# A change to a kernel

A Trainium2 kernel in raw Bass. Each change is traced through the code before it is run; then its result is given, and at the end why.

## The inputs

From the reference program:

~~~python
kernel_name = 'mk_adaln_d2_jaxref_r8_b175e1'
~~~

The reference program's inputs, by name, type and shape:

~~~text
L0_attn_x: float32 [16, 256, 128]
L0_attn_Wq: float32 [128, 128]
L0_attn_bq: float32 [128]
L0_attn_Wk: float32 [128, 128]
L0_attn_bk: float32 [128]
L0_attn_Wv: float32 [128, 128]
L0_attn_bv: float32 [128]
L0_attn_Wo: float32 [128, 128]
L0_attn_bo: float32 [128]
L0_attn_scale: float32 [1]
L0_ffn_router_weight: float32 [32, 128]
L0_ffn_e_score_bias: float32 [32]
L0_ffn_gate_up_proj: float32 [32, 128, 128]
L0_ffn_down_proj: float32 [32, 128, 64]
L0_ffn_shared_gate_w: float32 [128, 128]
L0_ffn_shared_up_w: float32 [128, 128]
L0_ffn_shared_down_w: float32 [128, 128]
L0_c: float32 [16, 128]
L0_wmod: float32 [128, 768]
L1_attn_qkv_w: float32 [384, 128]
L1_attn_qkv_b: float32 [384]
L1_attn_out_w: float32 [128, 128]
L1_attn_out_b: float32 [128]
L1_attn_gate_w: float32 [128, 128]
L1_attn_gate_b: float32 [128]
L1_attn_pos_bias: float32 [38, 16]
L1_attn_scale_embed: float32 [38, 8]
L1_attn_if_gain: float32 [16]
L1_ffn_Wr: float32 [128, 8]
L1_ffn_br: float32 [8]
L1_ffn_W1: float32 [8, 128, 128]
L1_ffn_b1: float32 [8, 128]
L1_ffn_W2: float32 [8, 128, 128]
L1_ffn_b2: float32 [8, 128]
L1_c: float32 [16, 128]
L1_wmod: float32 [128, 768]
~~~

## The kernel

This version passes the check below. Parts that the changes do not touch are left out, as marked.

~~~python
from contextlib import ExitStack
import numpy as np
import concourse.bass as bass
from concourse import mybir
ALU = mybir.AluOpType
ACT = mybir.ActivationFunctionType
AX_X = mybir.AxisListType.X
F32 = mybir.dt.float32
BF16 = mybir.dt.bfloat16
P = 128
B, L, D = 16, 256, 128
T = B * L
NT = T // P
TB = L // P
H, HD = 16, 8
HJ, HG = 4, 4
E0, I0, TOP_K = 32, 64, 6
PAIRS = E0 // 2
E1 = 8
CAP = T // E1
MT = 512
OFFSETS = sorted(set(range(33)) | {48, 64, 96, 128, 192})
NO = len(OFFSETS)
# ... lines 24 to 29 left out
class Count:
    def __init__(self, base=0):
        self.base, self.n = base, 0
    def up(self, k=1):
        self.n += k
        return k
    def now(self):
        return self.base + self.n
def shape_constants():
# ... lines 39 to 48 left out
    pair = np.zeros((96, PAIRS, P), np.float32)
    one = np.zeros((96, E1 + 1, P), np.float32)
    for part in range(3):
        for e in range(E0):
            pair[32 * part + e, e // 2, 64 * (e % 2):64 * (e % 2) + 64] = 1
# ... lines 54 to 56 left out
    return {
# ... lines 58 to 62 left out
        "c_pair": pair,
        "c_one": one,
        "c_upto": np.triu(np.ones((P, P), np.float32)),
        "c_headsum": np.pad(np.kron(np.eye(H, dtype=np.float32), np.ones((HD, 1), np.float32)),
                            ((0, 0), (3 * H, 3 * H))),
    }
def build(nc, t, out):
    ctx = ExitStack()
    with ctx:
        def sb(name, shape, dt=F32):
            return ctx.enter_context(nc.sbuf_tensor(name, shape, dt))
        def sem(name):
            return ctx.enter_context(nc.semaphore(name))
        ps = ctx.enter_context(nc.psum_tensor("ps", [P, 8, 512], F32))
        s = {}
        s["ident"] = sb("ident", [P, P])
        s["identb"] = sb("identb", [P, P], BF16)
        s["x"] = sb("x", [P, NT, D])
        s["modT"] = sb("modT", [P, 2, 6, B])
        s["pm5"] = sb("pm5", [P, TB * 2])
        s["eps"] = sb("eps", [P, TB * 2])
        load_stream(nc, s, t, ps, sb, sem)
        attention0(nc, s, t, ps)
        experts0(nc, s, t, ps)
        attention1(nc, s, t, ps)
        experts1(nc, s, t, ps)
        store_stream(nc, s, out)
def load_stream(nc, s, t, ps, sb, sem):
    x, modT = s["x"], s["modT"]
    with ExitStack() as ctx:
        cT = ctx.enter_context(nc.sbuf_tensor("ls_cT", [P, 2, B], F32))
        sT = ctx.enter_context(nc.sbuf_tensor("ls_sT", [P, 2, B], F32))
        wm = ctx.enter_context(nc.sbuf_tensor("ls_wm", [P, 2, 6 * D], F32))
        g1 = ctx.enter_context(nc.sbuf_tensor("ls_g1", [P, 2, 2, B], F32))
        g2 = ctx.enter_context(nc.sbuf_tensor("ls_g2", [P, 2, 2, B], F32))
        loaded = ctx.enter_context(nc.semaphore("ls_loaded"))
        silu_done = ctx.enter_context(nc.semaphore("ls_silu"))
        mod_done = ctx.enter_context(nc.semaphore("ls_mod"))
        dve = ctx.enter_context(nc.semaphore("ls_dve"))
        block = ctx.enter_context(nc.Block())
        @block.sync
        def _(sp):
            sp.dma_start(cT[:], t["cT"]).then_inc(loaded, 16)
            sp.dma_start(wm[:], t["wmod"]).then_inc(loaded, 16)
            sp.dma_start(s["ident"][:], t["c_ident"]).then_inc(loaded, 16)
            sp.dma_start(x[:], t["L0_attn_x"].rearrange("b (k p) d -> p (b k) d", p=P)).then_inc(loaded, 16)
        @block.scalar
        def _(act):
            act.wait_ge(loaded, 64)
            nc.scalar.activation(sT[:], cT[:], ACT.Silu).then_inc(silu_done, 1)
        @block.tensor
        def _(pe):
            pe.wait_ge(silu_done, 1)
# ... lines 116 to 119 left out
            mm.then_inc(mod_done, 1)
        @block.vector
        def _(v):
            c = Count()
            v.wait_ge(loaded, 64)
            nc.vector.tensor_copy(s["identb"][:], s["ident"][:]).then_inc(dve, c.up())
            nc.vector.memset(s["pm5"][:], -0.5).then_inc(dve, c.up())
            nc.vector.memset(s["eps"][:], EPS).then_inc(dve, c.up())
            v.wait_ge(mod_done, 1)
            for layer in range(2):
                nc.vector.tensor_copy(modT[:, layer], ps[:, layer, 0:6 * B].rearrange("p (j b) -> p j b", b=B)
                                      ).then_inc(dve, c.up())
            v.wait_ge(dve, c.now())
            for layer in range(2):
                scales, gates = modT[:, layer, 1:6:3, :], modT[:, layer, 2:6:3, :]
                nc.vector.tensor_scalar(scales, scales, 1.0, None, ALU.add).then_inc(dve, c.up())
                nc.vector.tensor_scalar(g1[:, layer], gates, 0.0, 2.0, ALU.is_ge, ALU.mult).then_inc(dve, c.up())
                nc.vector.tensor_scalar(g2[:, layer], gates, -1.0, None, ALU.mult).then_inc(dve, c.up())
                v.wait_ge(dve, c.now())
                nc.vector.tensor_tensor(g2[:, layer], g2[:, layer], gates, ALU.max).then_inc(dve, c.up())
                v.wait_ge(dve, c.now())
                nc.vector.tensor_scalar(g2[:, layer], g2[:, layer], 0.25, None, ALU.max).then_inc(dve, c.up())
                v.wait_ge(dve, c.now())
                nc.vector.scalar_tensor_tensor(gates, g1[:, layer], -1.0, g2[:, layer], ALU.add, ALU.mult
                                               ).then_inc(dve, c.up())
                v.wait_ge(dve, c.now())
# ... lines 146 to 150 left out
def hold(eng, sem, per, b, n):
    if per * b.k + n > 0:
        eng.wait_ge(sem, b.x * per + n)
def pipeline(eng, first, last, start, end, body, turns=3):
    passes = (end - start) // turns
    for k in range(first, start):
        body(Batch(k, k))
    with eng.Fori(0, passes) as i:
        for r in range(turns):
            body(Batch(i * turns + (start + r), start + r))
    for k in range(start + passes * turns, last):
        body(Batch(k, k))
def attention0(nc, s, t, ps):
    x, modT, ident, identb = s["x"], s["modT"], s["ident"], s["identb"]
# ... lines 165 to 168 left out
    with ExitStack() as ctx:
        def sb(name, shape, dt=F32):
            return ctx.enter_context(nc.sbuf_tensor("a0_" + name, shape, dt))
        def sem(name):
            return ctx.enter_context(nc.semaphore("a0_" + name))
# ... lines 174 to 176 left out
        scale = sb("scale", [P, 1])
# ... lines 178 to 183 left out
        stat, mv, rstd = sb("stat", [P, TB, 6]), sb("mv", [P, TB, 2]), sb("rstd", [P, TB])
        y = sb("y", [P, TB, D])
        hT = sb("hT", [P, L])
# ... lines 187 to 198 left out
        yo = sb("yo", [P, L])
        unit = sb("unit", [P, 1])
        parts_d = nc.dram_tensor("a0_parts_d", [2 * 3, P, L], BF16).ap()
        nparts_d = nc.dram_tensor("a0_nparts_d", [H, 3, L], BF16).ap()
        loaded, cleared, masks_done = sem("loaded"), sem("cleared"), sem("masks_done")
        stats_done, rstd_done, y_done = sem("stats_done"), sem("rstd_done"), sem("y_done")
        a_full, a_read = sem("a_full"), sem("a_read")
# ... lines 206 to 210 left out
        c_full, exp_done = sem("c_full"), sem("exp_done")
        pv_done, o_read = sem("pv_done"), sem("o_read")
# ... lines 213 to 220 left out
        def run(eng, order):
            ahead = {"D": -1, "C": 0, "M": 1, "N": 2, "S": 2, "A": 3, "L": 4}
            def body(b):
                for stage, step in order:
                    c = b + ahead[stage]
                    if 0 <= c.k < B:
                        step(c)
            pipeline(eng, -4, B + 1, 2, B - 4, body)
# ... lines 229 to 257 left out
        def _(pool):
            nc.gpsimd.memset(unit[:], 1.0).then_inc(cleared, 1)
            pool.wait_ge(cleared, 2)
            def rstd_of(b):
                pool.wait_ge(stats_done, b.x + 1)
                nc.gpsimd.tensor_tensor(rstd[:], mv[:, :, 1], s["eps"][:, 0:TB], ALU.add).then_inc(rstd_done, 1)
                pool.wait_ge(rstd_done, b.x * 2 + 1)
                nc.gpsimd.tensor_tensor(rstd[:], rstd[:], s["pm5"][:, 0:TB], ALU.pow).then_inc(rstd_done, 1)
# ... lines 266 to 283 left out
        def _(act):
            def modulate(b):
                hold(act, a_full, A_STEPS, b, 1)
                nc.scalar.activation(hT[:], ps[:, 6, 0:L], ACT.Identity, bias=sa[:], scale=ca[:]).then_inc(a_read, 1)
# ... lines 288 to 300 left out
                def step(b):
                    act.wait_ge(pv_done, b.x * HG + 2 * a + 2)
                    hold(act, d_full, D_STEPS, b, -3)
                    nc.scalar.activation(o[:, 2 * a:2 * a + 2], ps[:, 4 + a].rearrange("p (g n) -> p g n", n=L),
                                         ACT.Copy).then_inc(o_read, 1)
# ... lines 306 to 319 left out
        def _(pe):
# ... lines 321 to 379 left out
            def outputs(g):
                def step(b):
# ... lines 382 to 386 left out
                    for j in range(HJ):
                        h = HG * j + g
                        oo = ps[32 * j:32 * j + 32, 4 + g // 2, (g % 2) * L:(g % 2 + 1) * L]
                        nc.tensor.matmul(oo, vv[:, b.k % 3, 0, h, :], pr[:, g % 2, j, 0:L], start=True, stop=False,
                                         skip_group_check=True, tile_position=(0, 32 * j))
# ... lines 392 to 396 left out
            def turn_tokens(b):
                hold(pe, a_read, A_STEPS, b, 0)
                pe.wait_ge(y_done, b.x + 1)
                for k in range(TB):
                    mm = nc.tensor.transpose(ps[:, 6, k * P:(k + 1) * P], y[:, k, :], ident[:])
                mm.then_inc(a_full, 1)
# ... lines 403 to 437 left out
            def turn_back(b):
                pe.wait_ge(d_read, b.x * D_STEPS + 4)
                for k in range(TB):
                    mm = nc.tensor.transpose(ps[:, 7, k * P:(k + 1) * P], yo[:, k * P:(k + 1) * P], ident[:])
                mm.then_inc(d_full, 1)
# ... lines 443 to 453 left out
        def _(v):
# ... lines 455 to 464 left out
            def statistics(b):
# ... lines 466 to 474 left out
                n.then_inc(stats_done, 1)
            def normalise(b):
                v.wait_ge(rstd_done, b.x * 2 + 2)
                for k in range(TB):
                    n = nc.vector.tensor_scalar(y[:, k, :], x[:, bass.ds(b.x * TB + k, 1), :].rearrange("p a d -> p (a d)"),
                                                mv[:, k, 0:1], rstd[:, k:k + 1], ALU.subtract, ALU.mult)
                n.then_inc(y_done, 1)
            def rotate(which):
                def step(b):
                    cs, sn = ((cosq, sinq), (cosk, sink))[which]
                    if which == 0:
                        hold(v, split, 1, b, 0)
                    v.wait_ge(a_full, b.x * A_STEPS + 2 + which)
                    nc.vector.scalar_tensor_tensor(ra[:, which, :], ps[:, 6, 0:L], bcol[:, 2 * which:2 * which + 1],
                                                   cs[:], ALU.add, ALU.mult).then_inc(rotated, 1)
                    nc.vector.scalar_tensor_tensor(rb[:, which, :], ps[:, 6, L:2 * L],
                                                   bcol[:, 2 * which + 1:2 * which + 2], sn[:],
                                                   ALU.add, ALU.mult).then_inc(a_read, 1)
                return step
            def values(b):
                v.wait_ge(a_full, b.x * A_STEPS + 4)
# ... lines 496 to 499 left out
                n.then_inc(a_read, 1)
            def maxima(g, n):
                def step(b):
                    v.wait_ge(m_full, b.x * UN + 3 * g + n + 1)
                    bank = ps[:, (3 * g + n) % 2]
                    if n < 2:
                        dst, src = nmax[:, b.k % 3, 1, 2 * n:2 * n + 2, g], bank.rearrange("p (j n) -> p j n", j=2)
                    else:
                        dst, src = nmax[:, b.k % 3, 0, :, g], bank.rearrange("p (j n) -> p j n", j=HJ)
                    nc.vector.tensor_reduce(dst, src, AX_X, ALU.max, negate=True).then_inc(m_read, 1)
# ... lines 510 to 513 left out
            def split_max(b):
                v.wait_ge(nT_read, b.x + 1)
                hold(v, nstored, 16, b, 0)
                nc.vector.tensor_copy(nparts[:, 0], nT[:, 0]).then_inc(nsplit, 1)
                v.wait_ge(nsplit, b.x * 4 + 1)
                nc.vector.tensor_tensor(nT[:, 1], nT[:, 0], nparts[:, 0], ALU.subtract).then_inc(nsplit, 1)
# ... lines 520 to 522 left out
                hold(v, nspread, 16, b, 0)
                nc.vector.tensor_tensor(nparts[:, 2], nT[:, 1], nparts[:, 1], ALU.subtract).then_inc(nsplit, 1)
            def divide(k):
                def step(b):
                    oT = ps[:, 7].rearrange("p (g j r) -> p g j r", g=HG, j=HJ)
                    v.wait_ge(d_full, b.x * D_STEPS + 1 + k)
                    nc.vector.reciprocal(rden[:, k], oT[:, :, :, HD]).then_inc(dve_d, 1)
                    if k == 0:
                        nc.vector.tensor_copy(ga[:, 0:1], modT[:, 0, 2, bass.ds(b.x, 1)])
                        nc.vector.tensor_copy(ga[:, 1:2], gabo[:, bass.ds(b.x, 1)])
                    v.wait_ge(dve_d, b.x * TB + k + 1)
                    nc.vector.tensor_tensor(on[:, k].rearrange("p j g d -> p g j d"), oT[:, :, :, 0:HD],
                                            rden[:, k].unsqueeze(3).to_broadcast([P, HG, HJ, HD]), ALU.mult
                                            ).then_inc(d_read, 1)
                return step
            def residual(b):
                v.wait_ge(d_full, b.x * D_STEPS + 5)
                xs = x[:, bass.ds(b.x * TB, TB), :]
                nc.vector.tensor_tensor(xs, xs, ps[:, 7, 0:L].rearrange("p (k d) -> p k d", d=D), ALU.add
                                        ).then_inc(d_read, 1)
            run(v, [("M", maxima(2, 0)), ("M", maxima(2, 1)), ("M", maxima(2, 2)), ("S", values),
                    ("M", maxima(3, 0)), ("D", divide(0)), ("M", maxima(3, 1)), ("M", maxima(3, 2)),
                    ("D", divide(1)), ("A", rotate(0)), ("N", maxima(0, 0)), ("A", rotate(1)),
                    ("M", take_max), ("M", split_max), ("N", maxima(0, 1)), ("N", maxima(0, 2)), ("N", maxima(1, 0)),
                    ("L", statistics), ("N", maxima(1, 1)), ("D", residual), ("N", maxima(1, 2)),
                    ("L", normalise)])
def experts0(nc, s, t, ps):
    x, modT, ident = s["x"], s["modT"], s["ident"]
    NI, K, UNITS = T // MT, MT // P, PAIRS + 1
    HALVES = MT // L
    with ExitStack() as ctx:
        def sb(name, shape, dt=F32):
            return ctx.enter_context(nc.sbuf_tensor("e0_" + name, shape, dt))
        def sem(name):
            return ctx.enter_context(nc.semaphore("e0_" + name))
        wg, wu, wd = sb("wg", [P, UNITS, P]), sb("wu", [P, UNITS, P]), sb("wd", [P, UNITS, D])
        wr = sb("wr", [P, E0])
        bias = sb("bias", [P, E0])
# ... lines 561 to 587 stand in the diff
                sp.dma_start(dst[:], t[name]).then_inc(loaded, 16)
# ... lines 589 to 692 stand in the diff
                v.wait_ge(dve, c.now())
                nc.vector.tensor_tensor(rw[:], ex[:], den[:].unsqueeze(2).to_broadcast(wide), ALU.mult
                                        ).then_inc(dve, c.up())
# ... lines 696 to 753 stand in the diff
    HALVES = MT // L
    with ExitStack() as ctx:
        def sb(name, shape, dt=F32):
            return ctx.enter_context(nc.sbuf_tensor("e1_" + name, shape, dt))
        def sem(name):
            return ctx.enter_context(nc.semaphore("e1_" + name))
        w1, w2 = sb("w1", [P, E1, D]), sb("w2", [P, E1, D])
        b1, b2 = sb("b1", [P, E1]), sb("b2", [E1, D])
        wr, br = sb("wr", [P, E1]), sb("br", [P, E1])
        rank = sb("rank", [P, E1])
        onef, one = sb("onef", [96, E1 + 1, P]), sb("one", [96, E1 + 1, P], BF16)
        uptof, upto, ones = sb("uptof", [P, P]), sb("upto", [P, P], BF16), sb("ones", [P, P], BF16)
        gb, cb, sbb = sb("gb", [P, HALVES]), sb("cb", [P, HALVES]), sb("sb", [P, HALVES])
        stat, mv, rstd = sb("stat", [P, K, 6]), sb("mv", [P, K, 2]), sb("rstd", [P, K])
        y, hT, hg = sb("y", [P, K, D]), sb("hT", [P, MT]), sb("hg", [P, MT])
        lg, mx, den = sb("lg", [P, K, E1]), sb("mx", [P, K]), sb("den", [P, K])
        ex, oh, wt = sb("ex", [P, K, E1]), sb("oh", [P, K, E1]), sb("wt", [P, K, E1])
        gate = sb("gate", [P, K])
        ohb = sb("ohb", [P, K, E1], BF16)
        before = sb("before", [P, K + 1, E1])
        beforeb = sb("beforeb", [P, K, E1], BF16)
        rest, c3, wT = sb("rest", [E1, 2, MT]), sb("c3", [96, MT], BF16), sb("wT", [E1, MT])
        r, hm = sb("r", [P, 2, MT]), sb("hm", [P, 2, MT])
        yo = sb("yo", [P, MT])
        loaded = sem("loaded")
        stats_done, rstd_done, y_done, mod_done = sem("stats_done"), sem("rstd_done"), sem("y_done"), sem("mod_done")
        small_full, small_free = sem("small_full"), sem("small_free")
        logits_done, exp_done, chosen, w_done = sem("logits"), sem("exp"), sem("chosen"), sem("w_done")
        counted, split_done = sem("counted"), sem("split")
        sum_full, hg_done = sem("sum_full"), sem("hg_done")
        unit_full, relu_done, hidden_done = sem("unit_full"), sem("relu_done"), sem("hidden_done")
        down_done = sem("down_done")
        out_read, dve, setup = sem("out_read"), sem("dve"), sem("setup")
        block = ctx.enter_context(nc.Block())
        DVE, SMALL = 25, 4
        @block.sync
        def _(sp):
            for dst, name in ((w1, "e1_w1"), (w2, "e1_w2"), (b1, "e1_b1"), (b2, "L1_ffn_b2"), (wr, "L1_ffn_Wr"),
                              (onef, "c_one"), (uptof, "c_upto")):
                sp.dma_start(dst[:], t[name]).then_inc(loaded, 16)
            sp.dma_start(br[:], t["L1_ffn_br"].partition_broadcast(P)).then_inc(loaded, 16)
        @block.gpsimd
        def _(pool):
            with pool.Fori(0, NI) as i:
                pool.wait_ge(stats_done, i + 1)
                nc.gpsimd.tensor_tensor(rstd[:], mv[:, :, 1], s["eps"][:, 0:K], ALU.add).then_inc(rstd_done, 1)
                pool.wait_ge(rstd_done, i * 2 + 1)
                nc.gpsimd.tensor_tensor(rstd[:], rstd[:], s["pm5"][:, 0:K], ALU.pow).then_inc(rstd_done, 1)
        @block.scalar
        def _(act):
            with act.Fori(0, NI) as i:
                act.wait_ge(mod_done, i + 1)
                act.wait_ge(small_full, i * SMALL + 1)
                for k in range(HALVES):
                    a = nc.scalar.activation(hT[:, k * L:(k + 1) * L], ps[:, 1, k * L:(k + 1) * L], ACT.Identity,
                                             bias=sbb[:, k:k + 1], scale=cb[:, k:k + 1])
                a.then_inc(small_free, 1)
                act.wait_ge(logits_done, i + 1)
                nc.scalar.activation(ex[:], ex[:], ACT.Exp).then_inc(exp_done, 1)
                for u in range(E1):
                    act.wait_ge(unit_full, i * E1 + u + 1)
                    if u >= 2:
                        act.wait_ge(hidden_done, i * E1 + u - 1)
                    nc.scalar.activation(r[:, u % 2], ps[:, 2 + u % 2], ACT.Relu, bias=b1[:, u:u + 1]
                                         ).then_inc(relu_done, 1)
                act.wait_ge(down_done, (i + 1) * E1)
                for k in range(HALVES):
                    a = nc.scalar.activation(yo[:, k * L:(k + 1) * L], ps[:, 0, k * L:(k + 1) * L], ACT.Copy,
                                             scale=gb[:, k:k + 1])
                a.then_inc(out_read, 1)
        @block.tensor
        def _(pe):
            pe.wait_ge(setup, 1)
            with pe.Fori(0, NI) as i:
                pe.wait_ge(small_free, i * SMALL + 1)
                pe.wait_ge(y_done, i + 1)
                for k in range(K):
                    mm = nc.tensor.transpose(ps[:, 1, k * P:(k + 1) * P], y[:, k, :], ident[:])
                mm.then_inc(small_full, 1)
                pe.wait_ge(small_free, i * SMALL + 2)
                for k in range(K):
                    mm = nc.tensor.matmul(ps[:, 1, k * E1:(k + 1) * E1], hT[:, k * P:(k + 1) * P], wr[:],
                                          start=True, stop=True)
                mm.then_inc(small_full, 1)
                pe.wait_ge(chosen, i + 1)
# ... lines 839 to 868 left out
        def _(v):
# ... lines 870 to 879 left out
            with v.Fori(0, NI) as i:
# ... lines 881 to 897 left out
                wide = [P, K, E1]
# ... lines 899 to 964 left out
                xs = x[:, bass.ds(i * K, K), :]
# ... lines 966 to 968 left out
def attention1(nc, s, t, ps):
    x, modT, ident = s["x"], s["modT"], s["ident"]
    UNITS = [list(range(a, min(a + 4, NO))) for a in range(0, NO, 4)]
# ... lines 972 to 976 left out
    W = NO * H
    WK = -(-W // 64) * 64
    INV = float(1.0 / np.sqrt(np.float32(HD)))
    assert NU % 2 == 0
    with ExitStack() as ctx:
        def sb(name, shape, dt=F32):
            return ctx.enter_context(nc.sbuf_tensor("a1_" + name, shape, dt))
        def sem(name):
            return ctx.enter_context(nc.semaphore("a1_" + name))
# ... lines 986 to 997 left out
        stat, mv, rstd = sb("stat", [P, TB, 6]), sb("mv", [P, TB, 2]), sb("rstd", [P, TB])
        y, hT = sb("y", [P, TB, D]), sb("hT", [P, L])
# ... lines 1000 to 1006 left out
        lg = sb("lg", [P, TB * W])
        mx, den = sb("mx", [P, TB, H]), sb("den", [P, TB, H])
# ... lines 1009 to 1012 left out
        yo = sb("yo", [P, L])
        loaded, setup = sem("loaded"), sem("setup")
        stats_done, rstd_done, y_done = sem("stats_done"), sem("rstd_done"), sem("y_done")
        a_full, a_read = sem("a_full"), sem("a_read")
# ... lines 1017 to 1023 left out
        exp_done = sem("exp_done")
# ... lines 1025 to 1030 left out
        A, G, DD = 3, 3, 2
# ... lines 1032 to 1044 left out
        def run(eng, order):
            ahead = {"D": -1, "V": 0, "R": 0, "Q": 1, "A": 2, "N": 2}
            def body(b):
                for stage, step in order:
                    c = b + ahead[stage]
                    if 0 <= c.k < B:
                        step(c)
            pipeline(eng, -2, B + 1, 1, B - 2, body)
# ... lines 1053 to 1059 left out
        def _(pool):
# ... lines 1061 to 1064 left out
            def rstd_of(b):
                pool.wait_ge(stats_done, b.x + 1)
                nc.gpsimd.tensor_tensor(rstd[:], mv[:, :, 1], s["eps"][:, 0:TB], ALU.add).then_inc(rstd_done, 1)
                pool.wait_ge(rstd_done, b.x * 2 + 1)
                nc.gpsimd.tensor_tensor(rstd[:], rstd[:], s["pm5"][:, 0:TB], ALU.pow).then_inc(rstd_done, 1)
# ... lines 1070 to 1097 left out
        def _(act):
            act.wait_ge(setup, 2)
            def modulate(b):
                act.wait_ge(a_full, b.x * A + 1)
                nc.scalar.activation(hT[:], ps[:, 7, 0:L], ACT.Identity, bias=sa[:], scale=ca[:]).then_inc(a_read, 1)
# ... lines 1103 to 1118 left out
            def factors(n):
                def step(b):
                    cols = slice(512 * n, min(512 * n + 512, TB * W))
                    act.wait_ge(g_full, b.x * G + n + 1)
                    hold(act, qk_read, 1, b, 0)
                    nc.scalar.activation(g[:, cols], ps[:, 7, 0:cols.stop - cols.start], ACT.Identity,
                                         bias=inv[:], scale=INV).then_inc(g_read, 1)
                return step
            def exps(u):
                def step(b):
                    act.wait_ge(shifted, b.x + 1)
                    rows = slice(UNITS[u][0] * H, (UNITS[u][-1] + 1) * H)
                    nc.scalar.activation(pe8[:, :, rows, :],
                                         lg[:].rearrange("p (k w) -> p k w", k=TB)[:, :, rows].unsqueeze(3)
                                         .to_broadcast([P, TB, len(UNITS[u]) * H, HD]), ACT.Exp).then_inc(exp_done, 1)
# ... lines 1134 to 1145 left out
            def turn_tokens(b):
                hold(pe, d_read, DD, b + -2, 0)
                hold(pe, g_read, G, b, 0)
                hold(pe, a_read, A, b, 0)
                pe.wait_ge(y_done, b.x + 1)
                for k in range(TB):
                    mm = nc.tensor.transpose(ps[:, 7, k * P:(k + 1) * P], y[:, k, :], ident[:])
                mm.then_inc(a_full, 1)
# ... lines 1154 to 1219 left out
            def turn_back(b):
                pe.wait_ge(d_read, b.x * DD + 1)
                for k in range(TB):
                    mm = nc.tensor.transpose(ps[:, 7, k * P:(k + 1) * P], yo[:, k * P:(k + 1) * P], ident[:])
                mm.then_inc(d_full, 1)
            run(pe, [("V", turn_exps(0)), ("V", turn_exps(1)), ("Q", head_sums(2)), ("V", turn_exps(2)),
                     ("Q", head_sums(7)), ("V", turn_exps(3)), ("Q", head_sums(3)), ("V", turn_exps(4)),
                     ("D", project_out), ("Q", head_sums(4)), ("V", turn_exps(5)), ("D", turn_back),
# ... lines 1228 to 1245 left out
            def statistics(b):
                for k in range(TB):
                    nc.vector.bn_stats(stat[:, k, :], x[:, bass.ds(b.x * TB + k, 1), :].rearrange("p a d -> p (a d)")
                                       ).then_inc(dve_a, 1)
            def moments(b):
                v.wait_ge(dve_a, b.x * TB + TB)
                hold(v, a_read, A, b, 0)
                nc.vector.tensor_copy(ca[:], modT[:, 1, 1, bass.ds(b.x, 1)])
                nc.vector.tensor_copy(sa[:], modT[:, 1, 0, bass.ds(b.x, 1)])
                for k in range(TB):
                    n = nc.vector.bn_aggr(mv[:, k, :], stat[:, k, :])
                n.then_inc(stats_done, 1)
            def normalise(b):
                v.wait_ge(rstd_done, b.x * 2 + 2)
                for k in range(TB):
                    n = nc.vector.tensor_scalar(y[:, k, :], x[:, bass.ds(b.x * TB + k, 1), :].rearrange("p a d -> p (a d)"),
                                                mv[:, k, 0:1], rstd[:, k:k + 1], ALU.subtract, ALU.mult)
                n.then_inc(y_done, 1)
# ... lines 1264 to 1322 left out
            def gated(b):
                v.wait_ge(added, b.x * (NU + 1) + NU + 1)
                nc.vector.tensor_copy(ga[:, 0:1], modT[:, 1, 2, bass.ds(b.x, 1)])
                nc.vector.tensor_copy(ga[:, 1:2], gabo[:, bass.ds(b.x, 1)])
                v.wait_ge(r_read, b.x + 1)
                nc.vector.tensor_tensor(og[:], acc[:, b.k % 3, 0], gs[:, b.k % 3], ALU.mult).then_inc(og_done, 1)
            def residual(b):
                v.wait_ge(d_full, b.x * DD + 2)
                xs = x[:, bass.ds(b.x * TB, TB), :]
                nc.vector.tensor_tensor(xs, xs, ps[:, 7, 0:L].rearrange("p (k d) -> p k d", d=D), ALU.add
                                        ).then_inc(d_read, 1)
# ... lines 1334 to 1340 left out
def store_stream(nc, s, out):
    with nc.semaphore("st_stored") as stored, nc.Block() as block:
# ... lines 1343 to 1365 left out
    down = a["L0_ffn_down_proj"].reshape(PAIRS, 2, D, I0).transpose(0, 1, 3, 2).reshape(PAIRS, P, D)
# ... lines 1367 to 1396 left out
~~~

## The check

Each version is built for the chip and then run in the instruction-level simulator with its race detector on. The run must end, and the outputs must be finite and agree with the reference within bounds. A version can fail by a data race, a semaphore race, a deadlock, NaN or inf, wrong values, a read of memory that it has not written, or a refusal by the build. The simulator fills memory that was never written with NaN and refuses most reads of bytes that still belong to an earlier tile. The race detector takes semaphore waits and drains, with what follows from them, as order. Queue order serves between TensorE's matmuls and transposes, except in the row-tile case below; on another engine it does not order a compute instruction's write after an earlier compute instruction's read, whatever the distance. It also counts as data races, when nothing orders them, two engines on one PSUM bank and 32-partition quadrant, reads included; two matmuls from different row tiles of one tiling mode into one bank and quadrant; and two Pool instructions in which different Q7 cores both read or both write the same 16 partitions, the cores being counted from each operand's start partition. A wait on an engine's compute instruction covers its earlier compute instructions. Most reads of SBUF or PSUM bytes last written under another tensor's name are refused, padding included.

## Change 1, to the kernel above

~~~diff
--- before.py
+++ after.py
@@ -561,27 +561,41 @@
         pairf, pair = sb("pairf", [96, PAIRS, P]), sb("pair", [96, PAIRS, P], BF16)
         gb, cb, sbb = sb("gb", [P, HALVES]), sb("cb", [P, HALVES]), sb("sb", [P, HALVES])
         stat, mv, rstd = sb("stat", [P, K, 6]), sb("mv", [P, K, 2]), sb("rstd", [P, K])
-        y, hT = sb("y", [P, K, D]), sb("hT", [P, MT])
+        y, hT = sb("y", [P, K, D]), sb("hT", [P, 2, MT])
         mx, ex, den, rw = sb("mx", [P, K]), sb("ex", [P, K, E0]), sb("den", [P, K]), sb("rw", [P, K, E0])
         cor = sb("cor", [P, K, E0 + 2])
         top, rep, sel = sb("top", [P, K, 8]), sb("rep", [P, K, E0 + 2]), sb("sel", [P, K, E0])
-        rest, c3 = sb("rest", [E0, 2, MT]), sb("c3", [96, MT], BF16)
+        rest, c3 = sb("rest", [E0, 2, MT]), sb("c3", [96, 2, MT], BF16)
         sg, hm = sb("sg", [P, 2, MT]), sb("hm", [P, 2, MT])
         pause = sb("pause", [P, 1])
         up = sb("up", [P, 2, MT])
         yo = sb("yo", [P, MT])
-        loaded = sem("loaded")
-        stats_done, rstd_done, y_done, mod_done = sem("stats_done"), sem("rstd_done"), sem("y_done"), sem("mod_done")
-        small_full, small_free = sem("small_full"), sem("small_free")
+        loaded, setup = sem("loaded"), sem("setup")
+        stats_done, rstd_done, y_done = sem("stats_done"), sem("rstd_done"), sem("y_done")
+        a_full, a_read = sem("a_full"), sem("a_read")
+        o_full, o_read = sem("o_full"), sem("o_read")
         logits_done, exp_done, comb_done, split_done = sem("logits"), sem("exp"), sem("comb"), sem("split")
-        unit_full = sem("unit_full")
-        silu_done = sem("silu_done")
-        hidden_done = sem("hidden_done")
+        gates_full, ups_full = sem("gates_full"), sem("ups_full")
+        silu_done, up_done, hidden_done = sem("silu_done"), sem("up_done"), sem("hidden_done")
         down_done = sem("down_done")
-        up_done = sem("up_done")
-        sum_read, dve, setup = sem("sum_read"), sem("dve"), sem("setup")
+        gate_done, sum_read = sem("gate_done"), sem("sum_read")
+        dve = sem("dve")
         block = ctx.enter_context(nc.Block())
-        DVE, SMALL = 25, 4
+        A, DVE = 3, 25
+        def run(eng, order):
+            ahead = {"O": -1, "U": 0, "A": 1}
+            def body(b):
+                for stage, step in order:
+                    c = b + ahead[stage]
+                    if 0 <= c.k < NI:
+                        step(c)
+            pipeline(eng, -1, NI + 1, 1, NI - 1, body, turns=2)
+        def between(units, others):
+            out = []
+            for u, step in enumerate(units):
+                out.append(("U", step))
+                out += [(stage, f) for at, stage, f in others if at == u]
+            return out
         @block.sync
         def _(sp):
             for dst, name in ((wg, "e0_wg"), (wu, "e0_wu"), (wd, "e0_wd"), (wr, "e0_wr"), (pairf, "c_pair")):
@@ -589,104 +603,140 @@
             sp.dma_start(bias[:], t["L0_ffn_e_score_bias"].partition_broadcast(P)).then_inc(loaded, 16)
         @block.gpsimd
         def _(pool):
-            with pool.Fori(0, NI) as i:
-                pool.wait_ge(stats_done, i + 1)
+            def rstd_of(b):
+                pool.wait_ge(stats_done, b.x + 1)
                 nc.gpsimd.tensor_tensor(rstd[:], mv[:, :, 1], s["eps"][:, 0:K], ALU.add).then_inc(rstd_done, 1)
-                pool.wait_ge(rstd_done, i * 2 + 1)
+                pool.wait_ge(rstd_done, b.x * 2 + 1)
                 nc.gpsimd.tensor_tensor(rstd[:], rstd[:], s["pm5"][:, 0:K], ALU.pow).then_inc(rstd_done, 1)
+            run(pool, [("A", rstd_of)])
         @block.scalar
         def _(act):
-            with act.Fori(0, NI) as i:
-                act.wait_ge(mod_done, i + 1)
-                act.wait_ge(small_full, i * SMALL + 1)
+            def modulate(b):
+                act.wait_ge(a_full, b.x * A + 1)
                 for k in range(HALVES):
-                    a = nc.scalar.activation(hT[:, k * L:(k + 1) * L], ps[:, 1, k * L:(k + 1) * L], ACT.Identity,
-                                             bias=sbb[:, k:k + 1], scale=cb[:, k:k + 1])
-                a.then_inc(small_free, 1)
-                act.wait_ge(logits_done, i + 1)
+                    a = nc.scalar.activation(hT[:, b.k % 2, k * L:(k + 1) * L], ps[:, 1, k * L:(k + 1) * L],
+                                             ACT.Identity, bias=sbb[:, k:k + 1], scale=cb[:, k:k + 1])
+                a.then_inc(a_read, 1)
+            def router_exp(b):
+                act.wait_ge(logits_done, b.x + 1)
                 nc.scalar.activation(ex[:], ex[:], ACT.Exp).then_inc(exp_done, 1)
-                for u in range(UNITS):
-                    act.wait_ge(unit_full, i * UNITS + u + 1)
-                    if u >= 2:
-                        act.wait_ge(hidden_done, i * UNITS + u - 1)
-                    nc.scalar.activation(sg[:, u % 2], ps[:, 2 + u % 2], ACT.Silu).then_inc(silu_done, 1)
-                act.wait_ge(down_done, (i + 1) * UNITS)
+            def silu(u):
+                def step(b):
+                    par = (b.k + u) % 2
+                    act.wait_ge(gates_full, b.x * UNITS + u + 1)
+                    hold(act, up_done, UNITS, b, u - 1)
+                    nc.scalar.activation(sg[:, par], ps[:, 2 + par], ACT.Silu).then_inc(silu_done, 1)
+                return step
+            def gated(b):
+                act.wait_ge(down_done, b.x * UNITS + UNITS)
+                act.wait_ge(gate_done, b.x + 1)
                 for k in range(HALVES):
                     a = nc.scalar.activation(yo[:, k * L:(k + 1) * L], ps[:, 0, k * L:(k + 1) * L], ACT.Copy,
                                              scale=gb[:, k:k + 1])
                 a.then_inc(sum_read, 1)
+            run(act, between([silu(u) for u in range(UNITS)],
+                             [(1, "O", gated), (4, "A", modulate), (7, "A", router_exp)]))
         @block.tensor
         def _(pe):
             pe.wait_ge(setup, 1)
-            with pe.Fori(0, NI) as i:
-                pe.wait_ge(small_free, i * SMALL + 1)
-                pe.wait_ge(y_done, i + 1)
+            def unit(u):
+                def step(b):
+                    par = (b.k + u) % 2
+                    if u == 0:
+                        pe.wait_ge(a_read, b.x * A + 3)
+                        pe.wait_ge(split_done, b.x * 2 + 2)
+                    hold(pe, silu_done, UNITS, b, u - 1)
+                    nc.tensor.matmul(ps[:, 2 + par, :], wg[:, u, :], hT[:, b.k % 2, :], start=True, stop=True
+                                     ).then_inc(gates_full, 1)
+                    if u >= 2:
+                        down(u - 2)(b)
+                    elif b.k > 0:
+                        down(UNITS + u - 2)(b + -1)
+                    hold(pe, hidden_done, UNITS, b, u - 1)
+                    mm = nc.tensor.matmul(ps[:, 4 + par, :], wu[:, u, :], hT[:, b.k % 2, :], start=True, stop=True)
+                    if u >= 1:
+                        mm = nc.tensor.matmul(ps[:, 6 + par, :], pair[:, u - 1, :], c3[:, b.k % 2, :],
+                                              start=True, stop=True)
+                    mm.then_inc(ups_full, 1)
+                return step
+            def down(u):
+                def step(b):
+                    pe.wait_ge(hidden_done, b.x * UNITS + u + 1)
+                    if u == 0:
+                        hold(pe, sum_read, 1, b, 0)
+                    nc.tensor.matmul(ps[:, 0, :], wd[:, u, :], hm[:, (b.k + u) % 2, :],
+                                     start=(u == 0), stop=(u == UNITS - 1), skip_group_check=True
+                                     ).then_inc(down_done, 1)
+                return step
+            def last_downs(b):
+                if b.k == NI - 1:
+                    down(UNITS - 2)(b)
+                    down(UNITS - 1)(b)
+            def turn_back(b):
+                pe.wait_ge(sum_read, b.x + 1)
+                pe.wait_ge(a_read, b.x * A + 2 * A if b.k + 1 < NI else NI * A)
+                for k in range(K):
+                    mm = nc.tensor.transpose(ps[:, 1, k * P:(k + 1) * P], yo[:, k * P:(k + 1) * P], ident[:])
+                mm.then_inc(o_full, 1)
+            def turn_tokens(b):
+                pe.wait_ge(y_done, b.x + 1)
+                hold(pe, a_read, A, b, 0)
+                hold(pe, o_read, 1, b + -1, 0)
                 for k in range(K):
                     mm = nc.tensor.transpose(ps[:, 1, k * P:(k + 1) * P], y[:, k, :], ident[:])
-                mm.then_inc(small_full, 1)
-                pe.wait_ge(small_free, i * SMALL + 2)
-                for k in range(K):
-                    mm = nc.tensor.matmul(ps[:, 1, k * E0:(k + 1) * E0], hT[:, k * P:(k + 1) * P], wr[:],
+                mm.then_inc(a_full, 1)
+            def route(b):
+                pe.wait_ge(a_read, b.x * A + 1)
+                for k in range(K):
+                    mm = nc.tensor.matmul(ps[:, 1, k * E0:(k + 1) * E0], hT[:, b.k % 2, k * P:(k + 1) * P], wr[:],
                                           start=True, stop=True)
-                mm.then_inc(small_full, 1)
-                for u in range(UNITS + 1):
-                    if u < UNITS:
-                        if u >= 2:
-                            pe.wait_ge(hidden_done, i * UNITS + u - 1)
-                        nc.tensor.matmul(ps[:, 2 + u % 2, :], wg[:, u, :], hT[:], start=True, stop=True)
-                        mm = nc.tensor.matmul(ps[:, 4 + u % 2, :], wu[:, u, :], hT[:], start=True, stop=True)
-                        if u == 1:
-                            pe.wait_ge(small_free, i * SMALL + 3)
-                            pe.wait_ge(comb_done, i + 1)
-                            for k in range(K):
-                                tr = nc.tensor.transpose(ps[0:E0, 1, k * P:(k + 1) * P], sel[:, k, :], ident[:])
-                            tr.then_inc(small_full, 1)
-                            pe.wait_ge(split_done, i + 1)
-                        if u >= 1:
-                            mm = nc.tensor.matmul(ps[:, 6 + u % 2, :], pair[:, u - 1, :], c3[:], start=True, stop=True)
-                        mm.then_inc(unit_full, 1)
-                    if u >= 1:
-                        pe.wait_ge(hidden_done, i * UNITS + u)
-                        nc.tensor.matmul(ps[:, 0, :], wd[:, u - 1, :], hm[:, (u - 1) % 2, :],
-                                         start=(u == 1), stop=(u == UNITS), skip_group_check=True
-                                         ).then_inc(down_done, 1)
-                pe.wait_ge(sum_read, i + 1)
-                pe.wait_ge(small_free, i * SMALL + 4)
-                for k in range(K):
-                    mm = nc.tensor.transpose(ps[:, 1, k * P:(k + 1) * P], yo[:, k * P:(k + 1) * P], ident[:])
-                mm.then_inc(small_full, 1)
+                mm.then_inc(a_full, 1)
+            def turn_weights(b):
+                pe.wait_ge(a_read, b.x * A + 2)
+                pe.wait_ge(comb_done, b.x + 1)
+                for k in range(K):
+                    mm = nc.tensor.transpose(ps[0:E0, 1, k * P:(k + 1) * P], sel[:, k, :], ident[:])
+                mm.then_inc(a_full, 1)
+            run(pe, [("O", last_downs)] + between([unit(u) for u in range(UNITS)],
+                [(2, "O", turn_back), (4, "A", turn_tokens), (5, "A", route), (13, "A", turn_weights)]))
         @block.vector
         def _(v):
             v.wait_ge(loaded, 96)
             nc.vector.memset(cor[:], NEG)
             nc.vector.tensor_copy(pair[:], pairf[:]).then_inc(setup, 1)
-            nc.vector.memset(mx[:], 0.0).then_inc(small_free, 1)
-            v.wait_ge(small_free, 1)
-            with v.Fori(0, NI) as i:
-                c = Count(i * DVE)
-                for k in range(K):
-                    nc.vector.bn_stats(stat[:, k, :], x[:, bass.ds(i * K + k, 1), :].rearrange("p a d -> p (a d)")
-                                       ).then_inc(dve, c.up())
-                v.wait_ge(dve, c.now())
-                nc.vector.tensor_copy(gb[:], modT[:, 0, 5, bass.ds(i * HALVES, HALVES)])
-                nc.vector.tensor_copy(cb[:], modT[:, 0, 4, bass.ds(i * HALVES, HALVES)])
-                nc.vector.tensor_copy(sbb[:], modT[:, 0, 3, bass.ds(i * HALVES, HALVES)]).then_inc(mod_done, 1)
+            v.wait_ge(setup, 1)
+            wide = [P, K, E0]
+            lg = ps[:, 1, 0:K * E0].rearrange("p (k e) -> p k e", e=E0)
+            def statistics(b):
+                for k in range(K):
+                    nc.vector.bn_stats(stat[:, k, :], x[:, bass.ds(b.x * K + k, 1), :].rearrange("p a d -> p (a d)")
+                                       ).then_inc(dve, 1)
+            def moments(b):
+                v.wait_ge(dve, b.x * DVE + 4)
+                hold(v, a_read, A, b, 0)
+                nc.vector.tensor_copy(cb[:], modT[:, 0, 4, bass.ds(b.x * HALVES, HALVES)])
+                nc.vector.tensor_copy(sbb[:], modT[:, 0, 3, bass.ds(b.x * HALVES, HALVES)])
                 for k in range(K):
                     n = nc.vector.bn_aggr(mv[:, k, :], stat[:, k, :])
                 n.then_inc(stats_done, 1)
-                v.wait_ge(rstd_done, i * 2 + 2)
-                for k in range(K):
-                    n = nc.vector.tensor_scalar(y[:, k, :], x[:, bass.ds(i * K + k, 1), :].rearrange("p a d -> p (a d)"),
+            def normalise(b):
+                v.wait_ge(rstd_done, b.x * 2 + 2)
+                for k in range(K):
+                    n = nc.vector.tensor_scalar(y[:, k, :], x[:, bass.ds(b.x * K + k, 1), :].rearrange("p a d -> p (a d)"),
                                                 mv[:, k, 0:1], rstd[:, k:k + 1], ALU.subtract, ALU.mult)
                 n.then_inc(y_done, 1)
-                v.wait_ge(small_full, i * SMALL + 2)
-                lg = ps[:, 1, 0:K * E0].rearrange("p (k e) -> p k e", e=E0)
-                wide = [P, K, E0]
+            def logits(b):
+                c = Count(b.x * DVE + 4)
+                v.wait_ge(a_full, b.x * A + 2)
                 nc.vector.tensor_reduce(mx[:], lg, AX_X, ALU.max).then_inc(dve, c.up())
                 v.wait_ge(dve, c.now())
                 nc.vector.tensor_tensor(ex[:], lg, mx[:].unsqueeze(2).to_broadcast(wide), ALU.subtract
                                         ).then_inc(logits_done, 1)
-                v.wait_ge(exp_done, i + 1)
+                v.wait_ge(logits_done, b.x + 1)
+                nc.vector.memset(pause[:], 0.0).then_inc(a_read, 1)
+            def softmax(b):
+                c = Count(b.x * DVE + 5)
+                v.wait_ge(exp_done, b.x + 1)
                 nc.vector.tensor_reduce(den[:], ex[:], AX_X, ALU.add).then_inc(dve, c.up())
                 v.wait_ge(dve, c.now())
                 nc.vector.reciprocal(den[:], den[:]).then_inc(dve, c.up())
@@ -696,58 +746,81 @@
                 v.wait_ge(dve, c.now())
                 nc.vector.tensor_tensor(cor[:, :, 0:E0], rw[:], bias[:].unsqueeze(1).to_broadcast(wide), ALU.add
                                         ).then_inc(dve, c.up())
+            def top_eight(b):
+                c = Count(b.x * DVE + 9)
                 v.wait_ge(dve, c.now())
                 nc.vector.memset(pause[:], 0.0)
                 for k in range(K):
                     nc.vector.max(top[:, k, :], cor[:, k, :]).then_inc(dve, c.up())
+            def replace_six(b):
+                c = Count(b.x * DVE + 13)
                 v.wait_ge(dve, c.now())
                 nc.vector.memset(top[:, :, TOP_K:8], NEG).then_inc(dve, c.up())
                 v.wait_ge(dve, c.now())
                 nc.vector.memset(pause[:], 0.0)
                 for k in range(K):
                     nc.vector.match_replace(rep[:, k, :], top[:, k, :], cor[:, k, :], -NEG).then_inc(dve, c.up())
+            def chosen(b):
+                c = Count(b.x * DVE + 18)
                 v.wait_ge(dve, c.now())
                 nc.vector.tensor_tensor(sel[:], rep[:, :, 0:E0], cor[:, :, 0:E0], ALU.not_equal).then_inc(dve, c.up())
                 v.wait_ge(dve, c.now())
                 nc.vector.tensor_tensor(sel[:], sel[:], rw[:], ALU.mult).then_inc(dve, c.up())
                 v.wait_ge(dve, c.now())
                 nc.vector.tensor_reduce(den[:], sel[:], AX_X, ALU.add).then_inc(dve, c.up())
+            def weights(b):
+                c = Count(b.x * DVE + 21)
                 v.wait_ge(dve, c.now())
                 nc.vector.tensor_scalar(den[:], den[:], NORM_MIN, None, ALU.max).then_inc(dve, c.up())
                 v.wait_ge(dve, c.now())
-                nc.vector.reciprocal(den[:], den[:]).then_inc(small_free, 1)
-                v.wait_ge(small_free, i * SMALL + 3)
+                nc.vector.reciprocal(den[:], den[:]).then_inc(dve, c.up())
+                v.wait_ge(dve, c.now())
                 nc.vector.tensor_tensor(sel[:], sel[:], den[:].unsqueeze(2).to_broadcast(wide), ALU.mult
                                         ).then_inc(comb_done, 1)
-                v.wait_ge(small_full, i * SMALL + 3)
-                cT = ps[0:E0, 1, :]
-                nc.vector.tensor_copy(c3[0:E0, :], cT).then_inc(dve, c.up())
-                v.wait_ge(dve, c.now())
-                nc.vector.tensor_tensor(rest[:, 0, :], cT, c3[0:E0, :], ALU.subtract).then_inc(dve, c.up())
-                v.wait_ge(dve, c.now())
-                nc.vector.tensor_copy(c3[E0:2 * E0, :], rest[:, 0, :]).then_inc(dve, c.up())
-                v.wait_ge(dve, c.now())
-                nc.vector.tensor_tensor(rest[:, 1, :], rest[:, 0, :], c3[E0:2 * E0, :], ALU.subtract
-                                        ).then_inc(small_free, 1)
-                v.wait_ge(small_free, i * SMALL + 4)
-                nc.vector.tensor_copy(c3[2 * E0:3 * E0, :], rest[:, 1, :]).then_inc(split_done, 1)
-                for u in range(UNITS):
-                    v.wait_ge(silu_done, i * UNITS + u + 1)
-                    if u >= 2:
-                        v.wait_ge(down_done, i * UNITS + u - 1)
+            def split_first(b):
+                c = Count(b.x * DVE + 23)
+                cT, c3b = ps[0:E0, 1, :], c3[:, b.k % 2]
+                v.wait_ge(a_full, b.x * A + 3)
+                nc.vector.tensor_copy(c3b[0:E0, :], cT).then_inc(dve, c.up())
+                v.wait_ge(dve, c.now())
+                nc.vector.tensor_tensor(rest[:, 0, :], cT, c3b[0:E0, :], ALU.subtract).then_inc(a_read, 1)
+            def split_rest(b):
+                c, c3b = Count(b.x * DVE + 24), c3[:, b.k % 2]
+                v.wait_ge(a_read, b.x * A + 3)
+                nc.vector.tensor_copy(c3b[E0:2 * E0, :], rest[:, 0, :]).then_inc(dve, c.up())
+                v.wait_ge(dve, c.now())
+                nc.vector.tensor_tensor(rest[:, 1, :], rest[:, 0, :], c3b[E0:2 * E0, :], ALU.subtract
+                                        ).then_inc(split_done, 1)
+                v.wait_ge(split_done, b.x * 2 + 1)
+                nc.vector.tensor_copy(c3b[2 * E0:3 * E0, :], rest[:, 1, :]).then_inc(split_done, 1)
+            def hidden(u):
+                def step(b):
+                    par = (b.k + u) % 2
+                    v.wait_ge(silu_done, b.x * UNITS + u + 1)
+                    v.wait_ge(ups_full, b.x * UNITS + u + 1)
+                    hold(v, down_done, UNITS, b, u - 1)
                     if u == 0:
-                        nc.vector.tensor_tensor(hm[:, 0], sg[:, 0], ps[:, 4], ALU.mult).then_inc(hidden_done, 1)
-                        continue
-                    nc.vector.tensor_tensor(up[:, u % 2], sg[:, u % 2], ps[:, 4 + u % 2], ALU.mult
-                                            ).then_inc(up_done, 1)
-                    v.wait_ge(up_done, i * PAIRS + u)
-                    nc.vector.tensor_tensor(hm[:, u % 2], up[:, u % 2], ps[:, 6 + u % 2], ALU.mult
-                                            ).then_inc(hidden_done, 1)
-                v.wait_ge(small_full, i * SMALL + 4)
-                xs = x[:, bass.ds(i * K, K), :]
+                        nc.vector.tensor_tensor(hm[:, par], sg[:, par], ps[:, 4 + par], ALU.mult).then_inc(up_done, 1)
+                        v.wait_ge(up_done, b.x * UNITS + 1)
+                        nc.vector.memset(pause[:], 0.0).then_inc(hidden_done, 1)
+                        return
+                    nc.vector.tensor_tensor(up[:, par], sg[:, par], ps[:, 4 + par], ALU.mult).then_inc(up_done, 1)
+                    v.wait_ge(up_done, b.x * UNITS + u + 1)
+                    nc.vector.tensor_tensor(hm[:, par], up[:, par], ps[:, 6 + par], ALU.mult).then_inc(hidden_done, 1)
+                return step
+            def gate(b):
+                hold(v, sum_read, 1, b, 0)
+                nc.vector.tensor_copy(gb[:], modT[:, 0, 5, bass.ds(b.x * HALVES, HALVES)]).then_inc(gate_done, 1)
+            def residual(b):
+                v.wait_ge(o_full, b.x + 1)
+                xs = x[:, bass.ds(b.x * K, K), :]
                 nc.vector.tensor_tensor(xs, xs, ps[:, 1, :].rearrange("p (k d) -> p k d", d=D), ALU.add
-                                        ).then_inc(small_free, 1)
-                assert c.n == DVE, c.n
+                                        ).then_inc(o_read, 1)
+            run(v, between([hidden(u) for u in range(UNITS)],
+                           [(0, "A", statistics), (1, "A", moments), (2, "A", normalise), (3, "O", residual),
+                            (6, "A", logits), (8, "A", softmax), (9, "A", top_eight), (10, "A", replace_six),
+                            (11, "A", chosen), (12, "A", weights), (14, "A", split_first), (15, "A", split_rest),
+                            (16, "U", gate)]))
 def experts1(nc, s, t, ps):
     x, modT, ident = s["x"], s["modT"], s["ident"]
     NI, K = T // MT, MT // P
~~~

### Trace

1. The hunks, in order.
 - Allocations: hT becomes [P,2,MT] and c3 becomes [96,2,MT]. small_full/small_free split into a_full/a_read and o_full/o_read; unit_full splits into gates_full/ups_full. gate_done is added and mod_done goes. run and between are added.
 - Pool: the loop becomes rstd_of at stage A.
 - ACT: silu(u), gated (O), modulate and router_exp (A).
 - PE: unit(u) with down(u-2) inside it, last_downs, turn_back, turn_tokens, route and turn_weights, all four of the last on bank 1.
 - DVE setup: the mx memset and its small_free increment go; a wait on setup comes.
 - DVE: the body is cut into steps on dve, a_read, split_done, up_done and hidden_done.

2. Loop shape. NI = 8, UNITS = 17. `pipeline(eng, -1, NI + 1, 1, NI - 1, body, turns=2)` gives static bodies -1 and 0, three passes of k = 1, 2 (x = 1..6), then 7 and 8. With two turns, b.k % 2 equals the parity of the real batch. 17 is odd, so `(b.k + u) % 2` is the parity of the global unit g = 17b+u. Slots alternate across batch borders, and the loop's static k never crosses a guard: b.k > 0 holds, and c.k of 0 or 1 at stage O gives b.k + 1 < NI. Body 8 alone issues last_downs, with c.k = 7.

3. Does dve still come to 25? statistics 4; logits to 5; softmax 6, 7, 8, 9; top_eight to 13; replace_six 14 then 18; chosen 19, 20, 21; weights 22, 23; split_first 24; split_rest 25. Bases 4, 5, 9, 13, 18, 21, 23, 24 match. In body 0 batch 1 starts at 25. Every increment is DVE's own, in program order.

4. Unit ring, banks 2/3. PE writes gates g after silu_done >= g-1, meaning silu g-2 has read that bank. silu g waits up_done >= g-1, so the reader of sg[par] in hidden g-2 is done. g=0 and 1 hold nothing; g=2 waits 1; g=17 (b=1, u=0) waits 16. These agree.

5. Banks 4–7 and hm. ups g follow hidden_done >= g-1, so hidden g-2 has read both banks. hidden g waits down_done >= g-1, so hm[par] has been consumed by down g-2. For u=0, hm counts on up_done, then a wait, then a memset counts on hidden_done: one of each per unit, as later units give. Could `up[:, par]` be overwritten while hm g-2 reads it? hidden g-1 waits on its own up_done, whose instruction follows hm g-2 on DVE, so it is covered. The u=0 unit has that wait too.

6. Bank 0. Units 0 and 1 of body k issue down 15 and 16 of batch k-1. gated(k-1) waits down_done >= 17k. down(0) of batch k comes in unit 2 behind `hold(pe, sum_read, 1, b, 0)`, so it cannot start over an unread sum. The group's start falls on u=0 only; the other start=True matmuls are in other banks, and by the Trainium skill's PSUM page a first matmul clears bits only in its own bank. The sum survives.

7. Bank 1, a middle body k=3: PE order is turn_back(2), turn_tokens(4), route(4), turn_weights(4).
 - turn_back(2) waits a_read >= 12, all of batches 0..3, and sum_read >= 3.
 - turn_tokens(4) waits a_read >= 12 and o_read >= 3, so residual(2) has read the bank.
 - modulate(4) makes 13, then route; logits reads twice and, after waiting on logits_done, its memset makes 14; then turn_weights; the split_first subtraction makes 15.
 - Batch 5's turn_tokens waits 15. In the last bodies turn_back(6) and turn_back(7) both wait 24, which is all there is.

8. a_read is raised by two engines: can a wait be met by the wrong increment? modulate(b) follows a_full 3b+1, behind PE's wait for 3b. The memset follows route, behind 3b+1; the subtraction follows turn_weights, behind 3b+2. DVE's `hold(v, a_read, A, b, 0)` in moments precedes y_done, hence precedes modulate(b). Each value has one source.

9. mod_done is gone: who orders cb and sbb for ACT? moments writes them before normalise raises y_done; PE waits y_done, and modulate waits a_full, so the wait covers the earlier DVE writes. Their next write holds a_read >= 3b. gb has gate_done forward and sum_read >= b back.

10. Double buffers. modulate(k+1) rewrites the hT half of batch k-1; its a_full wait is on a transpose after all that batch's matmuls, and the skill states that MATMULs complete in program order. c3's half for k+1 was last read by unit 16 of batch k-1, whose ups_full hidden(16) waited for. All 96 rows are written before unit 0 waits split_done >= 2b+2. c3b at partitions 32 beside rest at 0 is the old operand pairing, and the next DVE instruction waits on its completion.

11. Smaller buffers. sel: chosen(b) rewrites it after split_first(b-1) waited for turn_weights. ex: logits(b) follows softmax's dve waits. y: normalise(k+1) follows a_full waits for batch k. rstd: pool's stats_done wait covers normalise of the batch before. mv: normalise's rstd_done wait covers pool's read, and DVE's own later waits cover normalise's. yo: gated(k-1) waits for downs issued after turn_back(k-2). rest, den, top and rep have DVE waits between read and rewrite. The pause memsets have up_done or dve waits between them. x rows of statistics and residual differ, and the row's own residual comes two bodies later.

12. Deadlock, body k. gated after silu(1) needs down(16), issued in unit 1 after its gate matmul; PE needs the sum in unit 2. residual after hidden(3) needs turn_back after unit 2, and turn_tokens after unit 4 needs that residual. modulate sits after silu(4), and route after unit 5 needs it; unit 5 asks only for silu and hidden of unit 3. logits after hidden(6) needs route; router_exp after silu(7) needs logits; softmax after hidden(8) is behind both. turn_weights after unit 13 needs weights after hidden(12); split_first after hidden(14) needs turn_weights. No cycle. Body -1 runs only the A chain; body 8 only last_downs, gated, turn_back and residual.

13. Removed initial small_free: the setup wait on DVE and PE covers cor, pair and, through loaded 96, the weights. Growth is 2 KiB for hT plus 1 KiB for c3, small. New operands keep one PSUM input per DVE instruction. The body of Batch is left out, but `c = b + ahead[stage]` in the passing code already uses it that way.

14. No fault stands. The riskiest access is bank 1, shared by four PE steps with four reading steps per trip; `hold(pe, o_read, 1, b + -1, 0)` with the a_read waits closes it. The forecast is a pass, with the remaining doubt on a missed ordering.

Verdict before the run: it passes the check (chance of passing: 90 in 100).

### Result

The version passed the check.

## Why change 1 passed

A near version deadlocked:

~~~text
DeadlockException: Deadlock detected!
simulate(): machine quiescent with 42 timeline(s) still parked — deadlock:
  core 0 I-4403: parked on SemWait { wait: SyncWait { sync_type: semaphore, id: 134, ant_name: Some("e0_stats_done"), wait_mode: sem_ge_reg, wait_value: None, wait_reg: Some("Pool_tmp_4400") }, receive_overhead_ns: 35 }
  core 0 I-4457: parked on SemWait { wait: SyncWait { sync_type: semaphore, id: 141, ant_name: Some("e0_logits"), wait_mode: sem_ge_imm, wait_value: Some(2), wait_reg: None }, receive_overhead_ns: 8 }
[cut]
~~~

From that version to this one:

~~~diff
--- before.py
+++ after.py
@@ -85,4 +85,6 @@
         attention0(nc, s, t, ps)
         experts0(nc, s, t, ps)
+        attention1(nc, s, t, ps)
+        experts1(nc, s, t, ps)
         store_stream(nc, s, out)
 def load_stream(nc, s, t, ps, sb, sem):
@@ -634,5 +636,5 @@
                 a.then_inc(sum_read, 1)
             run(act, between([silu(u) for u in range(UNITS)],
-                             [(1, "O", gated), (5, "A", modulate), (7, "A", router_exp)]))
+                             [(1, "O", gated), (4, "A", modulate), (7, "A", router_exp)]))
         @block.tensor
         def _(pe):
@@ -697,5 +699,5 @@
                 mm.then_inc(a_full, 1)
             run(pe, [("O", last_downs)] + between([unit(u) for u in range(UNITS)],
-                [(2, "O", turn_back), (5, "A", turn_tokens), (7, "A", route), (14, "A", turn_weights)]))
+                [(2, "O", turn_back), (4, "A", turn_tokens), (5, "A", route), (13, "A", turn_weights)]))
         @block.vector
         def _(v):
@@ -816,7 +818,7 @@
                                         ).then_inc(o_read, 1)
             run(v, between([hidden(u) for u in range(UNITS)],
-                           [(0, "A", statistics), (1, "A", moments), (3, "O", residual), (4, "A", normalise),
-                            (8, "A", logits), (9, "A", softmax), (10, "A", top_eight), (11, "A", replace_six),
-                            (12, "A", chosen), (13, "A", weights), (14, "A", split_first), (15, "A", split_rest),
+                           [(0, "A", statistics), (1, "A", moments), (2, "A", normalise), (3, "O", residual),
+                            (6, "A", logits), (8, "A", softmax), (9, "A", top_eight), (10, "A", replace_six),
+                            (11, "A", chosen), (12, "A", weights), (14, "A", split_first), (15, "A", split_rest),
                             (16, "U", gate)]))
 def experts1(nc, s, t, ps):
~~~

The easiest place to break was the cross-engine order around the router. On ACT, `(7, "A", router_exp)` stands between silu(7) and silu(8), and it waits `logits_done, b.x + 1`. On DVE, logits must therefore come before any step that needs silu(8). `(6, "A", logits)` puts it after hidden(6), which needs only silu(6). Route follows unit 5 on PE, and unit 5 needs silu and hidden only up to unit 3, so route can run first.

The near version had `(8, "A", logits)` with the same `(7, "A", router_exp)`. hidden(8) waits `silu_done` for unit 8, silu(8) is queued behind router_exp, and router_exp waits for logits, which is queued behind hidden(8). The first body with units is the static body 0, where the A stage is batch 1. The printed part of the message shows the ACT side of that: `e0_logits` parked with an immediate value of 2, which is `b.x + 1`; the lines for DVE's wait are cut. The Pool wait on `e0_stats_done` with a register value is likely the consequence: Pool has gone on into its loop, to batch 2, whose statistics DVE never reaches.

The rule comes from the code's own waits, with each engine issuing its steps in order.

Elsewhere the pass agrees with the counts: bank 1 is handed on by `a_read` and `o_read`, in the last body by `hidden_done`, and the two-slot rings by `silu_done`, `up_done`, `hidden_done` and `down_done`.

The trace in hindsight. The forecast was right. Step 12 decided it: it placed logits after hidden(6) and router_exp after silu(7) and found no cycle, though it did not spell out that hidden(6) needs only silu(6), the link the near version broke. Recounted and holding: `dve` 25 per batch, `a_read` 24 in all, passes over x = 1 to 6, the g-1 holds, 2 KiB plus 1 KiB of growth. Step 14 claims too much for `o_read` and `a_read`: in body 8 no turn_tokens has waited for residual(6), and `a_read` is already 24, so turn_back(7) is kept off that read by other waits, such as the `hidden_done` waits of batch 7's downs, which PE passes first and which cover the earlier DVE residual. The other steps hold. The pass settles for this run the doubt about a missed ordering and the use of `Batch`, whose body is left out and on which step 13 relied by analogy. The chip itself is not run.

To carry over. When a serial loop is cut into stages placed at unit numbers on several engines, check for each cross-engine wait that its producer stands behind no step that needs work queued after the waiter, as logits after hidden(8) did with router_exp after silu(7).
